# A change to a kernel

A Trainium2 kernel in raw Bass. Each change is traced through the code before it is run; then its result is given, and at the end why.

## The inputs

From the reference program:

~~~python
kernel_name = 'mk_conv_attn_hybrid_d4_conv_nhwc256_r2_5c16b1'
~~~

The reference program's inputs, by name, type and shape:

~~~text
x: float32 [1, 32, 32, 128]
L0_conv_qkv_w: float32 [384, 128]
L0_conv_qkv_b: float32 [384]
L0_conv_proj_w: float32 [128, 128]
L0_conv_proj_b: float32 [128]
L0_conv_rpb: float32 [8, 13, 13]
L1_conv_wq_proj: float32 [128, 128]
L1_conv_bq_proj: float32 [128]
L1_conv_wk_proj: float32 [128, 128]
L1_conv_bk_proj: float32 [128]
L1_conv_wv_proj: float32 [128, 128]
L1_conv_bv_proj: float32 [128]
L1_conv_wq_a: float32 [128, 128]
L1_conv_bq_a: float32 [128]
L1_conv_wk_a: float32 [128, 128]
L1_conv_bk_a: float32 [128]
L1_conv_wv_a: float32 [128, 128]
L1_conv_bv_a: float32 [128]
L1_conv_wo_a: float32 [128, 128]
L1_conv_bo_a: float32 [128]
L1_conv_conv_w: float32 [5, 5, 128, 128]
L1_conv_conv_b: float32 [128]
L1_conv_ln1_g: float32 [128]
L1_conv_ln1_b: float32 [128]
L1_conv_ln2_g: float32 [128]
L1_conv_ln2_b: float32 [128]
L2_attn_Wqkv: float32 [128, 384]
L2_attn_Wproj: float32 [128, 128]
L2_attn_bproj: float32 [128]
L2_ffn_Wr: float32 [128, 8]
L2_ffn_br: float32 [8]
L2_ffn_ln_g: float32 [8, 128]
L2_ffn_ln_b: float32 [8, 128]
L2_ffn_W1: float32 [8, 128, 512]
L2_ffn_b1: float32 [8, 512]
L2_ffn_W2: float32 [8, 512, 128]
L2_ffn_b2: float32 [8, 128]
L3_attn_W_q: float32 [128, 64]
L3_attn_W_k: float32 [128, 64]
L3_attn_W_v: float32 [128, 64]
L3_attn_W_o: float32 [64, 128]
L3_attn_b_o: float32 [128]
L3_ffn_gate_w: float32 [128, 8]
L3_ffn_gate_b: float32 [8]
L3_ffn_w1: float32 [8, 128, 512]
L3_ffn_b1: float32 [8, 512]
L3_ffn_w2: float32 [8, 512, 128]
L3_ffn_b2: float32 [8, 128]
~~~

## The kernel

This version passes the check below. Parts that the changes do not touch are left out, as marked.

~~~python
from contextlib import ExitStack
import concourse.bass as bass
from concourse import mybir
P = 128
IMG = 32
T = IMG * IMG // P
N = T * P
HALF = 512
F32 = mybir.dt.float32
F32R = mybir.dt.float32r
U32 = mybir.dt.uint32
U8 = mybir.dt.uint8
ALU = mybir.AluOpType
ACT = mybir.ActivationFunctionType
AX = mybir.AxisListType
# ... lines 16 to 18 left out
NH4, HD4 = 4, 32
# ... lines 20 to 24 left out
HEADS = T * NH8
# ... lines 26 to 30 left out
N0_ACT, N1_ACT = 2, 2
RADIUS = 32
U = 64
E = 8
FH = 512
FC = FH // P
# ... lines 37 to 44 left out
def act_copies(n, every):
    return n // every if every > 0 else n - n // -every
# ... lines 47 to 58 left out
KINDS = {
# ... lines 60 to 75 left out
    "stacked": [("n0_st", 16), ("n1_st", 16)],
    "values_turned_ps": [("n0_vt", T), ("n1_vt", T)],
    "values_copied": [("n0_vc", T), ("n1_vc", T)],
    "queries_split": [("n0_qm", T), ("n1_qm", T), ("n2_qm", T)],
# ... lines 80 to 93 stand in the diff
for _kind, _count in (("lg_ps", 2), ("lg", 1), ("ex", 1)):
    KINDS["expert_" + _kind] = [(f"m2_{_kind}", _count), (f"m3_{_kind}", _count)]
for _group in (("ln1", "nb", "nc", "nd"), ("ln2", "nn")):
    for _suffix, _count in (("norm", T), ("norm_st", T), ("norm_mv", T), ("var", 2), ("root", 2)):
        KINDS[f"{_group[0]}_{_suffix}_and_later"] = [(f"{x}_{_suffix}", _count) for x in _group]
for _suffix in ("q_ps", "k_ps", "v_ps", "q", "k", "v"):
    KINDS["attention_" + _suffix] = [(f"{x}_{_suffix}", 2) for x in ("n2", "n3")]
KINDS["attention_tps"] = [("na_tps", 2), ("nc_tps", 2)]
KINDS["attention_T"] = [("na_T", 2), ("nc_T", 2)]
PLACE = {name: (kind, sum(c for _, c in names[:i])) for kind, names in KINDS.items() for i, (name, _) in enumerate(names)}
# ... lines 104 to 110 left out
def build(nc, A, out):
    with ExitStack() as ctx:
# ... lines 113 to 115 left out
        def sb(name, shape, dt=F32):
            return ctx.enter_context(nc.sbuf_tensor(name, shape, dt))
        sems = {}
        def S(name):
            name = PLACE.get(name, (name, 0))[0]
            if name not in sems:
                sems[name] = ctx.enter_context(nc.semaphore(name))
            return sems[name]
        def at(name, k):
            return S(name), PLACE.get(name, (name, 0))[1] + k
        ps = ctx.enter_context(nc.psum_tensor("ps", [P, 8, HALF], F32))
        ident = sb("ident", [P, P])
# ... lines 128 to 132 left out
        neglo = sb("neglo", [P, 2])
        mask4 = sb("mask4", [P, NH4])
# ... lines 135 to 143 left out
        convw_low = over("convw_low", [P, 25, P])
        convw = sb("convw", [P, 25, P])
        late = sb("late", [P, 4 * P + 3 * U + 2 * E])
        w2a = late[:, 0:3 * P]
# ... lines 148 to 154 stand in the diff
        fb2 = sb("fb2", [E, P])
        onesr = sb("onesr", [P, P], F32R)
        rpbT = sb("rpbT", [33, NH8, REL + 2])
        cT = sb("cT", [P, N])
# ... lines 159 to 166 left out
        cmp_ = tabs[:, 0:HALF].rearrange("p (t i j) -> p t i j", t=T, i=E)
        cm2 = tabs[:, HALF:N].rearrange("p (t i j) -> p t i j", t=T, i=E)
# ... lines 169 to 174 left out
        nT = sb("nT", [P, N])
        KVP = (IMG + 4) ** 2
        kv_high = over("kv_high", [P, KVP])
        aT = sb("aT", [P, N])
        bT = sb("bT", [P, N])
# ... lines 180 to 182 left out
        oT = sb("oT", [P, N])
        aK = sb("aK", [P, T, P])
# ... lines 185 to 188 left out
        vaug1 = tabs[:, 7168 - T * (U + 1):7168].rearrange("p (t d) -> p t d", t=T)
        qst = fw1[:, :, :].rearrange("p e h -> p (e h)").rearrange("p (g n) -> p g n", g=4)
        kr = sb("kr", [P, 4, N], F32R)
        kfil = kr[:, :, :].rearrange("p a n -> p (a n)").rearrange("p (b g n) -> p b g n", b=2, g=4)
        kst = arena[:, 8 * HALF:8 * HALF + 4 * N].rearrange("p (g n) -> p g n", g=4)
        qr = sb("qr", [P, 2, NH8, P], F32R)
# ... lines 195 to 197 left out
        pS = arena[:, 0:4 * HALF].rearrange("p (a k) -> p a k", a=4)
        pT = sb("pT", [P, 8, HALF])
        oK = sb("oK", [P, 2, P])
        mx = sb("mx", [P, 2, 8])
        nmx = sb("nmx", [P, 16, 8])
        rs = sb("rs", [P, 2, 8])
# ... lines 204 to 221 left out
        rsm = sb("rsm", [P, T])
        kept = sb("kept", [P, T, E])
        before = sb("before", [P, T, E])
        before2 = sb("before2", [P, T, E])
# ... lines 226 to 231 stand in the diff
        places = cflat[:, 0:SLOTS]
        placecol = cflat[:, SLOTS:SLOTS + SC]
        placeoff = cflat[:, SLOTS + SC:SLOTS + SC + E]
        xpart = qr
        krf = kr[:, :, :].rearrange("p a n -> p (a n)")
        slot = sm
        slotd = krf[:, 2 * SLOTS:2 * SLOTS + N].rearrange("p (t n) -> p t n", t=T)
        slotrow = bT
# ... lines 240 to 242 left out
        qrf = qr[:, :, :, :].rearrange("p a h n -> p (a h n)")
# ... lines 244 to 258 left out
        def halves(t):
            return t[:, 0:HALF], t[:, HALF:N]
# ... lines 261 to 270 left out
        def copied(eng, name, m, every):
            if by_act(m, every):
                eng.wait_ge(*at(f"{name}_pta", act_copies(m + 1, every)))
            else:
                eng.wait_ge(*at(f"{name}_ptd", m + 1 - act_copies(m + 1, every)))
        block = ctx.enter_context(nc.Block())
        @block.sync
        def _(sp):
            sp.dma_start(xT[:, :], A["xT"]).then_inc(S("x_in"), 16)
            sp.dma_start(first[:, :], A["first"]).then_inc(S("first_in"), 16)
            sp.wait_ge(*at("rpb_zero", 1))
            sp.dma_start(rpbT[0:REL, :, :], A["rpbT"]).then_inc(S("rpb_in"), 16)
            sp.dma_start(rows[:, :], A["rows"].partition_broadcast(P)).then_inc(S("row_in"), 16)
# ... lines 284 to 290 stand in the diff
            sp.wait_ge(*at("n1_qm", T))
            sp.dma_start(fw1[:, :, :], A["m2_w1"]).then_inc(S("fw_in"), 16)
            for e in range(E):
                sp.wait_ge(*at("m2_w_high", e + 1))
                sp.wait_ge(*at("m2_w_low", e + 1))
                sp.dma_start(fw1[:, e, :], A["m3_w1"][:, e]).then_inc(S("fv_in"), 16)
                sp.wait_ge(*at("m2_fc2", 2 * (e + 1)))
                sp.dma_start(fw2[:, e, :, :], A["m3_w2"][:, e]).then_inc(S("fv_in"), 16)
            for i in range(2):
                sp.wait_ge(*at(f"y_ready_{i}", 1))
                sp.dma_start(out_v[:, 4 * i:4 * i + 4, :], aK[:, 4 * i:4 * i + 4, :]).then_inc(S("y_out"), 16)
            sp.wait_ge(*at("y_out", 2 * 16))
        @block.gpsimd
        def _(pool):
            link = Chain(pool, S("pool_chain"))
            def select(ap, pattern, base, mult, op=ALU.is_ge, fill=0.0):
                return pool.affine_select(out=ap, in_=ap, pattern=pattern, base=base, channel_multiplier=mult,
# ... lines 308 to 322 left out
            select(ident[:, :], [[-1, P]], 0, 1, ALU.not_equal, 1.0).then_inc(S("ident_ready"), 1)
# ... lines 324 to 344 left out
            pool.memset(neglo[64:128, 1:2], -1.0).then_inc(S("neglo_ready"), 1)
            pool.wait_ge(*at("neglo_ready", 1))
            def copy(dst, src):
                return pool.tensor_scalar(dst, src, 1.0, 0.0, ALU.mult, ALU.add)
            def round_parts(name):
                for u in range(16):
                    pool.wait_ge(*at(f"{name}_x", u + 1))
                    copy(pT[:, 4 + u % 4, :].bitcast(F32R), pT[:, u % 4, :]).then_inc(S(f"{name}_xh"), 1)
# ... lines 353 to 355 left out
            for layer, name in enumerate(("n0_q_b", "n1_q_b")):
                k = VEC[name][0]
                pool.tensor_scalar(qbias[:, layer, :], vcols[:, k:k + 4], HD8 ** -0.5, 0.0,
                                   ALU.mult, ALU.add).then_inc(S("q_bias"), 1)
# ... lines 360 to 365 left out
            link(select(mask4[:, :], [[-HD4, NH4]], 0, 1))
            link(select(mask4[:, :], [[HD4, NH4]], HD4 - 1, -1))
            pool.memset(vaug[:, :, :], 1.0).then_inc(S("ones_cols"), 1)
            pool.wait_ge(*at("ones_cols", 1))
            def small_consts():
# ... lines 371 to 373 left out
                link(pool.memset(band[:, :], 0.0))
                link(select(band[:, :], [[-1, P]], 0, 1, ALU.is_ge, NEG))
                link(select(band[:, :], [[1, P]], RADIUS, -1, ALU.is_ge, NEG))
# ... lines 377 to 382 stand in the diff
                        pool.wait_ge(*at(f"{name}_st", 16))
                    if name == "n1" and t == T - 1:
                        token_root("ln1", 0)
                    if t >= 2:
                        pool.wait_ge(*at(f"{name}_s", NH8 * (t - 1)))
                    pool.tensor_tensor(qr[:, t % 2, :, :].rearrange("p (g a) n -> p g a n", a=2),
                                       qst[:, :, P * t:P * t + P].unsqueeze(2).broadcast_to([P, 4, 2, P]),
                                       mask2[:, :].unsqueeze(1).unsqueeze(3).broadcast_to([P, 4, 2, P]),
                                       ALU.mult).then_inc(S(f"{name}_qm"), 1)
                    pool.wait_ge(*at(f"{name}_qm", t + 1))
                    if name == "n1":
                        if t >= 2:
                            pool.wait_ge(*at("n1_pv", 2 * (t - 1)))
# ... lines 396 to 398 left out
                        for j in range(KV):
                            r = pool.value_load(topi[t:t + 1, j:j + 1], min_val=0, max_val=T - 1)
                            pool.tensor_tensor(vfil[:, t % 2, j:j + 1, :], vaug[:, bass.ds(r, 1), :],
                                               ones[:, 0:1].unsqueeze(2).broadcast_to([P, 1, VW]),
                                               ALU.mult).then_inc(S("v_gathered"), 1)
                            pool.wait_ge(*at("v_gathered", KV * t + j + 1))
            def add_bias(i):
                v = aK[:, 4 * i:4 * i + 4, :]
                pool.wait_ge(*at("na_norm", 4 * i + 4))
                pool.tensor_tensor(v, v, row("L2_attn_bproj").unsqueeze(1).broadcast_to([P, 4, P]),
                                   ALU.add).then_inc(S("xb2_ready"), 1)
            def split_heads(name, src, mask, nh, scores, tiles=T):
                for t in range(tiles):
# ... lines 412 to 417 left out
                    pool.tensor_tensor(qm[:, t % 2, 0:nh, :],
                                       src[:, P * t:P * t + P].unsqueeze(1).broadcast_to([P, nh, P]),
                                       mask[:, :].unsqueeze(2).broadcast_to([P, nh, P]),
                                       ALU.mult).then_inc(S(f"{name}_qm"), 1)
# ... lines 422 to 426 left out
            pool.tensor_tensor(convw_low[:, :, :], convw[:, :, :], convw_high[:, :, :].bitcast(F32),
                               ALU.subtract).then_inc(S("conv_w_low"), 1)
            pool.wait_ge(*at("n0_sr", HEADS))
            pool.memset(kvpad[:, :, :], 0.0).then_inc(S("kvpad_zero"), 1)
            pool.memset(vaug1[:, :, U:U + 1], 1.0).then_inc(S("ones_cols"), 1)
# ... lines 432 to 435 left out
            for i in range(2):
                pool.tensor_tensor(kvpad[:, 2 + 16 * i:18 + 16 * i, 2:2 + IMG],
                                   halves(bT)[i].rearrange("p (r w) -> p r w", w=IMG),
                                   halves(cT)[i].rearrange("p (r w) -> p r w", w=IMG),
                                   ALU.add).then_inc(S("kvpad_ready"), 1)
            round_parts("n1")
            pool.wait_ge(*at("kv_high", 1))
            pool.tensor_tensor(kv_low, kvpad.rearrange("p r w -> p (r w)"), kv_high[:, :].bitcast(F32),
                               ALU.subtract).then_inc(S("kv_low"), 1)
# ... lines 445 to 454 left out
            def w_high(e):
                if e == 0:
                    pool.wait_ge(*at("fw_in", 32))
                if e >= 2:
                    pool.wait_ge(*at("m2_fc1", 8 * (e - 1)))
                copy(wpart2[:, e % 2, 0, :], fw1[:, e, :]).then_inc(S("m2_w_high"), 1)
# ... lines 461 to 464 left out
            for e in range(E):
                dst = (bT, cT)[e % 2]
# ... lines 467 to 470 left out
                pool.tensor_scalar(dst[:, :], nT[:, :], col("L2_ffn_ln_g", e), col("L2_ffn_ln_b", e),
                                   ALU.mult, ALU.add).then_inc(S("m2_xe"), 1)
                if 1 <= e < E - 1:
                    w_high(e + 1)
            def count(dst, pattern, mult):
                return pool.iota(dst, pattern, base=0, channel_multiplier=mult, allow_small_or_imprecise_dtypes=True)
            count(places, [[1, SLOTS]], 0).then_inc(S("places_ready"), 1)
            count(placecol, [[P, SC]], 1).then_inc(S("places_ready"), 1)
# ... lines 479 to 490 stand in the diff
            pool.tensor_tensor(xpart[:, 1, :, :], bK[:, :, :], xpart[:, 0, :, :].bitcast(F32), ALU.subtract).then_inc(S("x_low"), 1)
            pool.wait_ge(*at("m3_slot", 1))
            pool.tensor_tensor(slotd, ident[:, :].unsqueeze(1).broadcast_to([P, T, P]),
                               slot[:, :].unsqueeze(2).broadcast_to([P, T, P]), ALU.mult).then_inc(S("slot_diagonal"), 1)
            pool.wait_ge(*at("y_clean", 1))
            pool.tensor_tensor(aK[:, 0:4, :], aK[:, 0:4, :], cK[:, 0:4, :], ALU.add).then_inc(S("y_ready_0"), 1)
        @block.scalar
        def _(act):
            def evac2(dst, banks, ready, done, bias=None):
                for i in range(2):
                    act.wait_ge(*at(ready, i + 1))
                    if bias is None:
                        ins = act.activation(halves(dst)[i], ps[:, banks[i], :], ACT.Copy)
                    else:
                        ins = act.activation(halves(dst)[i], ps[:, banks[i], :], ACT.Identity, bias=bias)
                    ins.then_inc(S(done), 1)
            def turned_half(dst, bank, ready, done, i, rows=P):
                act.wait_ge(*at(ready, i + 1))
                act.activation(halves(dst)[i][0:rows], ps[0:rows, bank + i, :], ACT.Copy).then_inc(S(done), 1)
            def stack_parts(name, layer):
                for u in range(16):
# ... lines 512 to 515 left out
                    bias = qbias[:, layer, k:k + 1] if u % 2 else col(f"{name}_k_b", k)
                    act.activation(pT[:, u % 4, :], ps[:, u % 4, :], ACT.Identity, bias=bias,
                                   scale=HD8 ** -0.5 if u % 2 else 1.0).then_inc(S(f"{name}_x"), 1)
# ... lines 519 to 521 left out
            def evac_pT(name, m, w):
# ... lines 523 to 525 left out
                act.activation(pT[:, m % 8, 0:w], ps[:, 4 + m % 2, 0:w], ACT.Copy).then_inc(S(f"{name}_pta"), 1)
            def o_copy(name, t, bank, rows=P):
                act.wait_ge(*at(f"{name}_ot", t + 1))
                act.activation(oT[0:rows, P * t:P * t + P], ps[0:rows, bank, 0:P], ACT.Copy).then_inc(S(f"{name}_oT"), 1)
            def output_steps(name, s):
                t, r = divmod(s - O_COPY, NH8)
                if r == 0 and 0 <= t < T:
                    act.wait_ge(*at(f"{name}_pv", 2 * t + 2))
                    act.activation(vsb[:, :, :], ps[:, 6 + t % 2, 0:2 * P].rearrange("p (a n) -> p a n", a=2),
                                   ACT.Copy).then_inc(S(f"{name}_vc"), 1)
# ... lines 536 to 539 left out
            act.activation(convw_high[:, :, :], convw[:, :, :], ACT.Copy).then_inc(S("conv_w_high"), 1)
            for s in range(HEADS + N0_V + 17):
                n = s - N0_EXP
                if 0 <= n < HEADS:
# ... lines 544 to 546 left out
                    act.activation(v, v, ACT.Exp, bias=nmx[:, t, h:h + 1]).then_inc(S("n0_p"), 1)
# ... lines 548 to 560 left out
            for s in range(HEADS + N1_V + 17):
                n = s - N1_EXP
                if 0 <= n < HEADS:
                    act.wait_ge(*at("n1_nmx", n + 1))
                    if n >= 8:
                        act.wait_ge(*at("n1_pt", n - 7))
                    act.activation(pS8[:, n % 8, :], ps[:, n % N1_S, :], ACT.Exp,
                                   bias=nmx[:, n // NH8, n % NH8:n % NH8 + 1]).then_inc(S("n1_p"), 1)
# ... lines 569 to 577 left out
            for s in range(T + 6):
                if s < T:
                    act.wait_ge(*at("n2_nmx", s + 1))
                    for h in range(NH4):
                        v = pS[:, s % 4, P * h:P * h + P]
                        act.activation(v, v, ACT.Exp, bias=nmx[:, s, h:h + 1]).then_inc(S("n2_p"), 1)
# ... lines 584 to 587 left out
                if 0 <= t < T:
                    act.wait_ge(*at("n2_pt", t + 1))
                    if t >= 4:
                        act.wait_ge(*at("n2_pv", t - 3))
                    act.activation(pT[:, t % 4, :], ps[:, 2 + t % 2, :], ACT.Copy).then_inc(S("n2_pta"), 1)
            def router_exp(pre):
                act.wait_ge(*at(f"{pre}_lg", 1))
                act.activation(ex[:, :, :], lg[:, :, :], ACT.Exp).then_inc(S(f"{pre}_ex"), 1)
            def expert_layer(pre, func):
                def x_high(e):
                    if e >= 2:
                        act.wait_ge(*at("m2_fc1", 8 * (e - 1)))
                    act.activation(xpart2[:, e % 2, 0, :], nT[:, :], ACT.Identity, bias=col("L2_ffn_ln_b", e),
                                   scale=col("L2_ffn_ln_g", e)).then_inc(S("m2_x_high"), 1)
# ... lines 602 to 605 left out
                for e in range(E):
                    if 1 <= e < E - 1:
                        x_high(e + 1)
                    for c in range(2 * FC):
# ... lines 610 to 612 left out
                        act.activation(hid(e)[:, c // 2, HALF * (c % 2):HALF * (c % 2) + HALF], ps[:, c % 4, :], func,
                                       bias=col("L2_ffn_b1", FC * e + c // 2)
                                       ).then_inc(S(f"{pre}_h"), 1)
                    if e == 0:
                        for i in range(2):
                            act.wait_ge(*at(f"{pre}_cwt_ps", i + 1))
                            act.activation(cwT[:, HALF * i:HALF * i + HALF], ps[0:E, 4 + i, :],
                                           ACT.Copy).then_inc(S(f"{pre}_cwT"), 1)
            evac2(oT, (0, 1), "nb_tps", "nb_T")
            evac2(nT, (2, 3), "nn_tps", "m2_xT")
            expert_layer("m2", ACT.Gelu)
            for i in range(2):
# ... lines 625 to 646 stand in the diff
            act.wait_ge(*at("m3_gathered", T))
            for c in (0, 2):
                w = min(HALF, SLOTS - HALF * c)
                act.activation(xg[:, HALF * c:HALF * c + w], ps[:, c, 0:w], ACT.Copy).then_inc(S("m3_xg_act"), 1)
                if c == 0:
                    act.wait_ge(*at("slotrow_ps", 1))
                    act.activation(slotrow[:, :].rearrange("p (a n) -> p a n", a=2), ps[:, 6:8, :],
                                   ACT.Copy).then_inc(S("slotrow"), 1)
            def turned_high(g):
                act.wait_ge(*at("m3_turned_ps", g + 1))
                k0, k1 = TURNS[g]
                act.activation(ypart[:, 0, k0:k1, :], ps[:, 1 + g % 2, 0:P * (k1 - k0)].rearrange("p (k c) -> p k c", c=P),
                               ACT.Copy).then_inc(S("m3_high"), 1)
            for e in range(E):
                for c in range(FC):
# ... lines 662 to 664 left out
                    act.activation(hid3(e)[:, c, :], ps[:, 3 + 2 * (e % 2) + c // 2, CAP * (c % 2):CAP * (c % 2) + CAP],
                                   ACT.Relu, bias=col("L3_ffn_b1", FC * e + c)).then_inc(S("m3_h"), 1)
# ... lines 667 to 671 left out
            for i in range(2):
                act.wait_ge(*at("m3_combined", 15 + 5 * i))
                act.activation(halves(cT)[i], ps[:, 3 + i, :], ACT.Copy).then_inc(S("m3_outT"), 1)
        @block.tensor
        def _(pe):
            def mm(dst, lhsT, rhs, start=True, stop=True):
                return pe.matmul(dst, lhsT, rhs, start=start, stop=stop, skip_group_check=True)
            def turn4(bank, srcs, cols=P, rows=P):
                for j, src in enumerate(srcs):
                    ins = pe.transpose(ps[0:rows, bank, cols * j:cols * j + cols], src, ident[0:cols, 0:cols])
                return ins
            def product(ready, banks, w, src, rows=P):
                for i in range(2):
                    mm(ps[0:rows, banks[i], :], w, halves(src)[i]).then_inc(S(ready), 1)
# ... lines 686 to 690 left out
            def tokens_to_channels(ready, banks, src, norm):
                for i in range(2):
                    pe.wait_ge(*at(norm, 4 * i + 4))
                    turn4(banks[i], [src[:, 4 * i + j, :] for j in range(4)]).then_inc(S(ready), 1)
# ... lines 695 to 895 left out
            def experts(pre, x_ready, w_ready):
# ... lines 897 to 919 left out
                for e in range(E):
# ... lines 921 to 932 left out
                    if e == 0:
                        pe.wait_ge(*at(f"{pre}_cw", 1))
                        for i in range(2):
                            for j in range(4):
                                ins = pe.transpose(ps[0:E, 4 + i, P * j:P * j + P], cw[:, 4 * i + j, :], ident[:, :])
# ... lines 938 to 942 left out
            router("m2", 0, 4, oT, "nb_T", range(0, 4))
            tokens_to_channels("nn_tps", (2, 3), cK, "nn_norm")
            router("m2", 0, 4, oT, "nb_T", range(4, T))
# ... lines 946 to 950 left out
                    pe.wait_ge(*at(name, e + 1))
            experts("m2", m2_parts, m2_w)
            pe.wait_ge(*at("w3_in", 16))
# ... lines 954 to 999 stand in the diff
            mm(ps[:, 3, 0:T * E], upper[:, :], rank[:, :, :], stop=False)
            pe.wait_ge(*at("m3_before", 2))
            mm(ps[:, 3, E:T * E], ones[:, :], before[:, 0:T - 1, :], start=False).then_inc(S("m3_pos"), 1)
            pe.wait_ge(*at("x_high", 1))
            pe.wait_ge(*at("x_low", 1))
            cuts = [(c, HALF * c, min(HALF * c + HALF, SLOTS)) for c in range(3)]
            for t in range(T):
                pe.wait_ge(*at("m3_hot_ready", t + 1))
                for a in range(2):
                    for c, k0, k1 in cuts:
                        ins = mm(ps[:, c, 0:k1 - k0], xpart[:, a, t, :], hot(t)[:, k0:k1],
# ... lines 1011 to 1024 left out
            def m3_turn(g):
# ... lines 1026 to 1029 left out
                turn4(1 + g % 2, [yT[:, P * k:P * k + P] for k in range(k0, k1)]).then_inc(S("m3_turned_ps"), 1)
            def m3_out_turn(i):
                pe.wait_ge(*at("m3_outT", i + 1))
                turn4(5 + i, [halves(cT)[i][:, P * j:P * j + P] for j in range(4)]).then_inc(S("m3_out_ps"), 1)
# ... lines 1034 to 1075 left out
        def _(dve):
# ... lines 1077 to 1094 left out
            def stats_of(name, src, t):
                dve.bn_stats(st[:, NORMS.index(name) % 3, t, :], src[:, t, :]).then_inc(S(f"{name}_norm_st"), 1)
            def mean_of(name, t):
                k = NORMS.index(name) % 3
                dve.wait_ge(*at(f"{name}_norm_st", t + 1))
                dve.bn_aggr(mv[:, k, t, :], st[:, k, t, :]).then_inc(S(f"{name}_norm_mv"), 1)
                if t % 4 == 3:
                    dve.wait_ge(*at(f"{name}_norm_mv", t + 1))
                    dve.tensor_scalar(ve[:, k, t - 3:t + 1], mv[:, k, t - 3:t + 1, 1], 1e-5, None,
                                      ALU.add).then_inc(S(f"{name}_var"), 1)
# ... lines 1105 to 1151 left out
            def evac_values(ready, done, banks, dst, bias=None, halves_of=(0, 1)):
                for i in halves_of:
                    dve.wait_ge(*at(ready, i + 1))
                    d = dst(i)
                    w = d.shape[1] * d.shape[2] * d.shape[3]
                    src = ps[:, banks[i], 0:w].rearrange("p (t h d) -> p t h d", t=4, h=d.shape[2])
                    if bias is None:
                        ins = dve.tensor_copy(d, src)
                    else:
                        ins = dve.tensor_tensor(d, src, bias.rearrange("p (h d) -> p h d", d=HD8).unsqueeze(1)
                                                .broadcast_to(list(d.shape)), ALU.add)
                    ins.then_inc(S(done), 1)
# ... lines 1164 to 1175 left out
            def normalise(name, t, bank, nh, hd, step=None):
                step = step or hd + 1
                o = ps[:, bank, 0:nh * step].rearrange("p (h d) -> p h d", h=nh)
                if t >= 2:
                    dve.wait_ge(*at(f"{name}_ot", t - 1))
                link(dve.reciprocal(rs[:, t % 2, 0:nh], o[:, :, hd]))
                dve.tensor_tensor(oK[:, t % 2, 0:nh * hd].rearrange("p (h d) -> p h d", h=nh), o[:, :, 0:hd],
                                  rs[:, t % 2, 0:nh].unsqueeze(2).broadcast_to([P, nh, hd]),
                                  ALU.mult).then_inc(S(f"{name}_o"), 1)
# ... lines 1185 to 1275 left out
            for s in range(HEADS + N1_V + 17):
# ... lines 1277 to 1294 left out
                if s < HEADS:
                    dve.wait_ge(*at("n1_s", s + 1))
                    dve.tensor_reduce(nmx[:, s // NH8, s % NH8:s % NH8 + 1], ps[:, s % N1_S, :], AX.X, ALU.max,
                                      negate=True).then_inc(S("n1_nmx"), 1)
# ... lines 1299 to 1363 left out
            def router_logits(pre, k, bank):
# ... lines 1365 to 1368 left out
                dve.tensor_tensor(lg[:, :, :], lg[:, :, :], over_experts(lm[:, :]), ALU.subtract).then_inc(S(f"{pre}_lg"), 1)
# ... lines 1370 to 1379 left out
            def x_low(e):
                if e >= 2:
                    dve.wait_ge(*at("m2_fc1", 8 * (e - 1)))
                dve.wait_ge(*at("m2_xe", e + 1))
                dve.wait_ge(*at("m2_x_high", e + 1))
                dve.tensor_tensor(xpart2[:, e % 2, 1, :], (bT, cT)[e % 2][:, :], xpart2[:, e % 2, 0, :].bitcast(F32),
                                  ALU.subtract).then_inc(S("m2_x_low"), 1)
            def w_low(e):
                dve.wait_ge(*at("m2_w_high", e + 1))
                dve.tensor_tensor(wpart2[:, e % 2, 1, :], fw1[:, e, :], wpart2[:, e % 2, 0, :].bitcast(F32),
                                  ALU.subtract).then_inc(S("m2_w_low"), 1)
            def accumulate(pre, acc):
                for e in range(E):
# ... lines 1393 to 1395 left out
                    for t in range(T):
# ... lines 1397 to 1400 left out
                        dve.scalar_tensor_tensor(acc[:, t, :], ps[:, 4 + 2 * (e % 2) + t // 4, P * (t % 4):P * (t % 4) + P],
                                                 cw[:, t, e:e + 1], acc[:, t, :],
                                                 ALU.mult, ALU.add).then_inc(S(f"{pre}_acc"), 1)
# ... lines 1404 to 1420 left out
            link(dve.scalar_tensor_tensor(ex[:, :, :], rank[:, :, :], 2.0, ex[:, :, :], ALU.is_lt, ALU.mult))
            link(dve.tensor_reduce(sm[:, :], ex[:, :, :], AX.X, ALU.add))
            link(dve.reciprocal(rsm[:, :], sm[:, :]))
            dve.tensor_tensor(cw[:, :, :], ex[:, :, :], over_experts(rsm[:, :]), ALU.mult).then_inc(S("m2_cw"), 1)
            for i in range(2):
                dve.wait_ge(*at("m2_b2_ps", i + 1))
                v = aK[:, 4 * i:4 * i + 4, :]
                dve.tensor_tensor(v, ps[:, 6 + i, :].rearrange("p (t c) -> p t c", t=4), v, ALU.add).then_inc(S("m2_b2"), 1)
            dve.wait_ge(*at("m2_b2", 2))
            accumulate("m2", aK)
            dve.wait_ge(*at("m2_acc", T * E))
# ... lines 1432 to 1468 stand in the diff
            router_logits("m3", 1, 2)
            link(dve.tensor_scalar(kept[:, :, :], lg[:, :, :], 0.0, None, ALU.is_ge))
            link(dve.tensor_tensor(cm2, kept[:, :, :].unsqueeze(2).broadcast_to([P, T, E, E]), tril, ALU.mult))
            link(dve.tensor_reduce(cw[:, :, :], cm2, AX.X, ALU.add))
            dve.scalar_tensor_tensor(rank[:, :, :], cw[:, :, :], 1.0, kept[:, :, :], ALU.is_lt, ALU.mult).then_inc(S("m3_hot"), 1)
            dve.wait_ge(*at("m3_hot", 1))
            link(dve.tensor_tensor(before[:, 1:T, :], rank[:, 1:T, :], rank[:, 0:T - 1, :], ALU.add))
            link(dve.tensor_copy(before[:, 0, :], rank[:, 0, :]))
            link(dve.tensor_tensor(before2[:, 2:T, :], before[:, 2:T, :], before[:, 0:T - 2, :], ALU.add))
            link(dve.tensor_copy(before2[:, 0:2, :], before[:, 0:2, :]))
            dve.tensor_tensor(before[:, 4:T, :], before2[:, 4:T, :], before2[:, 0:4, :], ALU.add).then_inc(S("m3_before"), 1)
            dve.tensor_copy(before[:, 0:4, :], before2[:, 0:4, :]).then_inc(S("m3_before"), 1)
            dve.wait_ge(*at("m3_ex", 1))
            link(dve.tensor_reduce(sm[:, :], ex[:, :, :], AX.X, ALU.add))
            link(dve.reciprocal(rsm[:, :], sm[:, :]))
# ... lines 1484 to 1492 left out
            dve.tensor_scalar(slot[:, :], slot[:, :], -1.0, None, ALU.add).then_inc(S("m3_slot"), 1)
# ... lines 1494 to 1499 left out
            dve.tensor_copy(xg[:, HALF:2 * HALF], ps[:, 1, :]).then_inc(S("m3_xg_dve"), 1)
# ... lines 1501 to 1507 left out
            def turned_low(g):
                dve.wait_ge(*at("m3_high", g + 1))
                k0, k1 = TURNS[g]
                dve.tensor_tensor(ypart[:, 1, k0:k1, :], ps[:, 1 + g % 2, 0:P * (k1 - k0)].rearrange("p (k c) -> p k c", c=P),
                                  ypart[:, 0, k0:k1, :].bitcast(F32), ALU.subtract).then_inc(S("m3_low"), 1)
            made = 0
            for e in range(E):
# ... lines 1515 to 1518 left out
                dve.tensor_scalar(yT[:, CAP * e:CAP * e + CAP], ps[:, 0 if e % 2 else 7, 0:CAP], col("L3_ffn_b2", e), 0.5,
                                  ALU.add, ALU.mult).then_inc(S("m3_y"), 1)
# ... lines 1521 to 1589 left out
~~~

## The check

Each version is built for the chip and then run in the instruction-level simulator with its race detector on. The run must end, and the outputs must be finite and agree with the reference within bounds. A version can fail by a data race, a semaphore race, a deadlock, NaN or inf, wrong values, a read of memory that it has not written, or a refusal by the build. The simulator fills memory that was never written with NaN and refuses most reads of bytes that still belong to an earlier tile. The race detector takes semaphore waits and drains, with what follows from them, as order. Queue order serves between TensorE's matmuls and transposes, except in the row-tile case below; on another engine it does not order a compute instruction's write after an earlier compute instruction's read, whatever the distance. It also counts as data races, when nothing orders them, two engines on one PSUM bank and 32-partition quadrant, reads included; two matmuls from different row tiles of one tiling mode into one bank and quadrant; and two Pool instructions in which different Q7 cores both read or both write the same 16 partitions, the cores being counted from each operand's start partition. A wait on an engine's compute instruction covers its earlier compute instructions. Most reads of SBUF or PSUM bytes last written under another tensor's name are refused, padding included.

## Change 1, to the kernel above

~~~diff
--- before.py
+++ after.py
@@ -80,14 +80,14 @@
     "scores_ps": [("n0_s", HEADS), ("n1_s", HEADS), ("n2_s", T * NH4), ("n3_s", T)],
     "scores_read": [("n0_sr", HEADS), ("n2_sr", T)],
     "row_maxima": [("n0_nmx", 2 * T), ("n1_nmx", HEADS), ("n2_nmx", T), ("n3_nmx", T)],
-    "probabilities": [("n0_p", HEADS), ("n1_p", HEADS), ("n2_p", T * NH4), ("n3_p", T)],
-    "turned_p_ps": [("n0_pt", HEADS), ("n1_pt", HEADS), ("n2_pt", T), ("n3_pt", 2 * T)],
-    "turned_p_act": [("n0_pta", act_copies(HEADS, N0_ACT)), ("n1_pta", act_copies(HEADS, N1_ACT)), ("n2_pta", T), ("n3_pta", T)],
-    "turned_p_dve": [("n0_ptd", HEADS - act_copies(HEADS, N0_ACT)), ("n1_ptd", HEADS - act_copies(HEADS, N1_ACT)), ("n3_ptd", T)],
-    "with_values_ps": [("n0_pv", HEADS // 4), ("n1_pv", HEADS // 4), ("n2_pv", T), ("n3_pv", T)],
-    "output": [("n0_o", T), ("n1_o", T), ("n2_o", T), ("n3_o", T)],
-    "turned_output_ps": [("n0_ot", T), ("n1_ot", T), ("n2_ot", T), ("n3_ot", T)],
-    "turned_output": [("n0_oT", T), ("n1_oT", T), ("n2_oT", T), ("n3_oT", T)],
+    "probabilities": [("n0_p", HEADS), ("n1_p", HEADS), ("n2_p", T * NH4), ("n3_p", 2 * T)],
+    "turned_p_ps": [("n0_pt", HEADS), ("n1_pt", HEADS), ("n2_pt", T)],
+    "turned_p_act": [("n0_pta", act_copies(HEADS, N0_ACT)), ("n1_pta", act_copies(HEADS, N1_ACT)), ("n2_pta", T)],
+    "turned_p_dve": [("n0_ptd", HEADS - act_copies(HEADS, N0_ACT)), ("n1_ptd", HEADS - act_copies(HEADS, N1_ACT))],
+    "with_values_ps": [("n0_pv", HEADS // 4), ("n1_pv", HEADS // 4), ("n2_pv", T), ("n3_pv", 2 * T)],
+    "output": [("n0_o", T), ("n1_o", T), ("n2_o", T)],
+    "turned_output_ps": [("n0_ot", T), ("n1_ot", T), ("n2_ot", T)],
+    "turned_output": [("n0_oT", T), ("n1_oT", T), ("n2_oT", T), ("n3_oT", 4)],
     "projected_ps": [("n0_proj", T), ("n1_proj", T), ("n2_proj", T), ("n3_proj", T)],
     "residual_added": [("n0_add", T), ("n1_add", T), ("n2_add", T), ("n3_add", T)],
 }
@@ -148,7 +148,8 @@
         w2p = late[:, 3 * P:4 * P]
         w3q = late[:, 4 * P:4 * P + 3 * U].rearrange("p (a u) -> p a u", a=3)
         rout = late[:, 4 * P + 3 * U:].rearrange("p (a e) -> p a e", a=2)
-        w3o = sb("w3o", [U, P])
+        w3o = sb("w3o", [U + 1, P + 1])
+        w3qk = sb("w3qk", [P, 2, 2, U])
         fw1 = sb("fw1", [P, E, FH])
         convw_high = over("convw_high", [P, 25, P])
         fw2 = sb("fw2", [P, E, FC, P])
@@ -226,6 +227,8 @@
         lmask = sb("lmask", [P, T], U8)
         nanm = sb("nanm", [P, T, P], U8)
         fills = sb("fills", [P, 1, P])
+        q_high, k_stack, q_low, k_high = (kr[:, i, :] for i in range(4))
+        k_masked = qr[:, :, :, :].rearrange("p b h n -> p (b h n)")
         xpart2 = kr[:, :, :].rearrange("p (b a) n -> p b a n", b=2)
         wpart2 = qr[:, :, :, :].rearrange("p b (a c) n -> p b a (c n)", a=2)
         cflat = convw[:, :, :].rearrange("p k c -> p (k c)")
@@ -284,7 +287,7 @@
             sp.dma_start(w1[:, :, :], A["w1"]).then_inc(S("w1_in"), 16)
             sp.dma_start(convw[:, :, :], A["convw"]).then_inc(S("conv_in"), 16)
             sp.dma_start(late[:, :], A["late"]).then_inc(S("late_in"), 16)
-            sp.dma_start(w3o[:, :], A["w3o"]).then_inc(S("w3_in"), 16)
+            sp.dma_start(w3o[0:U, 0:P], A["w3o"]).then_inc(S("w3_in"), 16)
             sp.dma_start(fb2[:, :], A["fb2"]).then_inc(S("fb2_in"), 16)
             sp.wait_ge(*at("conv_ps", 2))
             sp.dma_start(fw2[:, :, :, :], A["m2_w2"]).then_inc(S("fw_in"), 16)
@@ -377,6 +380,10 @@
                 link(pool.memset(tril8[:, :, :], 1.0))
                 link(select(tril8[:, :, :], [[1, E], [-1, E]], -1, 0))
                 link(pool.memset(fills[:, :, :], 0.0))
+                link(pool.memset(w3o[0:U, P:P + 1], 0.0))
+                link(pool.memset(w3o[U:U + 1, 0:P], 0.0))
+                pool.memset(w3o[U:U + 1, P:P + 1], 1.0).then_inc(S("w3_sums"), 1)
+                pool.wait_ge(*at("w3_sums", 1))
             def split_stacks(name):
                 for t in range(T):
                     if t == 0:
@@ -479,12 +486,22 @@
             count(placeoff, [[CAP, E]], 0).then_inc(S("places_ready"), 1)
             copy(onesr[:, :], ones[:, :]).then_inc(S("places_ready"), 1)
             pool.wait_ge(*at("places_ready", 4))
+            pool.wait_ge(*at("late_in", 16))
+            copy(w3qk[:, :, :, :], w3q[:, 0:2, :].unsqueeze(2).broadcast_to([P, 2, 2, U])).then_inc(S("w3_twice"), 1)
+            pool.wait_ge(*at("w3_twice", 1))
+            pool.wait_ge(*at("m2_fc1", 8 * E))
+            pool.memset(k_high[U:U + 1, :].bitcast(F32), 1.0).then_inc(S("n3_ones"), 1)
+            pool.wait_ge(*at("n3_ones", 1))
             token_roots("nc")
             for t in range(0, T, 4):
                 v = aK[:, t:t + 4, :]
                 pool.wait_ge(*at("nc_norm", t + 4))
                 link(pool.tensor_tensor(v, v, row("L3_attn_b_o").unsqueeze(1).broadcast_to([P, 4, P]), ALU.add))
                 pool.tensor_tensor(v, v, bK[:, t:t + 4, :], ALU.add).then_inc(S("xb3_ready"), 1)
+            for i in range(2):
+                pool.wait_ge(*at("n3_k", i + 1))
+                copy(halves(k_high)[i][0:U], halves(k_stack)[i][0:U].bitcast(F32)).then_inc(S("n3_k_high"), 1)
+                pool.wait_ge(*at("n3_k_high", i + 1))
             token_roots("nd")
             pool.wait_ge(*at("nd_norm", T))
             pool.wait_ge(*at("x_high", 1))
@@ -625,22 +642,29 @@
                 turned_half(nT, 0, "nc_tps", "nc_T", i)
             for i in range(2):
                 act.wait_ge(*at("n3_q_ps", i + 1))
-                act.activation(halves(bT)[i][0:U], ps[U:2 * U, 2 + i, :], ACT.Copy).then_inc(S("n3_k"), 1)
-            for s in range(T + 3):
-                if s < T:
-                    act.wait_ge(*at("n3_nmx", s + 1))
-                    if s >= 2:
-                        act.wait_ge(*at("n3_pt", 2 * (s - 1)))
-                    act.activation(pS[:, 2 * (s % 2):2 * (s % 2) + 2, :], ps[:, 2 * (s % 2):2 * (s % 2) + 2, :], ACT.Exp,
-                                   bias=nmx[:, s, 0:1]).then_inc(S("n3_p"), 1)
-                if s >= 3:
-                    o_copy("n3", s - 3, 6 + (s - 3) % 2, U)
-                t = s - 1
-                if 0 <= t < T:
-                    act.wait_ge(*at("n3_pt", 2 * t + 2))
-                    if t >= 2:
-                        act.wait_ge(*at("n3_pv", t - 1))
-                    act.activation(pT[:, 2 * (t % 2) + 1, :], ps[:, 5, :], ACT.Copy).then_inc(S("n3_pta"), 1)
+                act.activation(halves(q_high)[i], ps[:, 2 + i, :], ACT.Copy, scale=U ** -0.5).then_inc(S("n3_q_high"), 1)
+                act.wait_ge(*at("n3_k_ps", i + 1))
+                act.activation(halves(k_masked)[i], ps[:, 4 + i, :], ACT.Copy, scale=neglo[:, 1:2]).then_inc(S("n3_k_masked"), 1)
+            def maxima_row(i):
+                act.wait_ge(*at("n3_row_ps", i + 1))
+                act.activation(halves(q_low)[i][U:U + 1], ps[0:1, 7, :], ACT.Copy).then_inc(S("n3_row"), 1)
+            def turned_sums(u):
+                act.wait_ge(*at("n3_pv", T * (u // 2 + 1)))
+                act.activation(oT[0:U + 1, 2 * P * u:2 * P * u + 2 * P], ps[0:U + 1, 6 + u // 2, 2 * P * (u % 2):2 * P * (u % 2) + 2 * P],
+                               ACT.Copy).then_inc(S("n3_oT"), 1)
+            maxima_row(0)
+            for g in range(2 * T):
+                act.wait_ge(*at("n3_st", g + 1))
+                if g >= T:
+                    act.wait_ge(*at("n3_pv", g - T + 1))
+                act.activation(pT[:, g % T, :], ps[:, 4 + g % 2, :], ACT.Exp).then_inc(S("n3_p"), 1)
+                if g == 5:
+                    maxima_row(1)
+                if g == 10:
+                    turned_sums(0)
+                    turned_sums(1)
+            turned_sums(2)
+            turned_sums(3)
             evac2(nT, (0, 1), "nd_tps", "nd_T")
             act.activation(xpart[:, 0, :, :], bK[:, :, :], ACT.Copy).then_inc(S("x_high"), 1)
             router_exp("m3")
@@ -954,46 +978,72 @@
             pe.wait_ge(*at("m2_acc", T * E))
             channels_half("nc", 0)
             channels_half("nc", 1)
+            pe.wait_ge(*at("w3_twice", 1))
             for i in range(2):
                 pe.wait_ge(*at("nc_T", i + 1))
-                mm(ps[:, 2 + i, :], w3q[:, 0:2, :].rearrange("p a u -> p (a u)"), halves(nT)[i]).then_inc(S("n3_q_ps"), 1)
+                for a, name in enumerate(("n3_q_ps", "n3_k_ps")):
+                    mm(ps[:, 2 + 2 * a + i, :], w3qk[:, a, :, :].rearrange("p r u -> p (r u)"), halves(nT)[i]).then_inc(S(name), 1)
             for i in range(2):
                 values_half("n3", i, w3q[:, 2, :], U)
+            def n3_scores(t):
+                if t >= 2:
+                    pe.wait_ge(*at("n3_nmx", t - 1))
+                for i in range(2):
+                    mm(ps[:, 2 * (t % 2) + i, :], q_high[:, P * t:P * t + P], halves(k_stack)[i], stop=False)
+                    ins = mm(ps[:, 2 * (t % 2) + i, :], q_low[0:U, P * t:P * t + P], halves(k_stack)[i][0:U], start=False)
+                ins.then_inc(S("n3_s"), 1)
+            def n3_maxima_row(i):
+                pe.wait_ge(*at("n3_nmx", 4 * i + 4))
+                if i:
+                    pe.wait_ge(*at("n3_row", 1))
+                for j in range(4):
+                    ins = mm(ps[0:1, 7, P * j:P * j + P], nmx[:, 4 * i + j, 0:1], ident[:, :])
+                ins.then_inc(S("n3_row_ps"), 1)
+            def n3_turned_scores(g):
+                i, j = divmod(g, T)
+                if j == 0:
+                    pe.wait_ge(*at("n3_row", i + 1))
+                if g >= 2:
+                    pe.wait_ge(*at("n3_p", g - 1))
+                mm(ps[:, 4 + g % 2, :], k_stack[:, P * j:P * j + P], halves(q_high)[i], stop=False)
+                mm(ps[:, 4 + g % 2, :], k_high[0:U + 1, P * j:P * j + P], halves(q_low)[i][0:U + 1],
+                   start=False).then_inc(S("n3_st"), 1)
+            def n3_with_values(g):
+                i, j = divmod(g, T)
+                pe.wait_ge(*at("n3_p", g + 1))
+                mm(ps[0:U + 1, 6 + i, :], vaug1[:, j, :], pT[:, j, :], start=j == 0, stop=j == T - 1).then_inc(S("n3_pv"), 1)
+            def n3_project(t):
+                pe.wait_ge(*at("n3_oT", t // 2 + 1))
+                if t < 4:
+                    pe.wait_ge(*at("n3_nmx", T))
+                else:
+                    pe.wait_ge(*at("n3_add", t - 3))
+                mm(ps[:, t % 4, 0:P + 1], oT[0:U + 1, P * t:P * t + P], w3o[:, :]).then_inc(S("n3_proj"), 1)
+            pe.wait_ge(*at("n3_q_high", 2))
             pe.wait_ge(*at("n3_q", 2))
             pe.wait_ge(*at("n3_k", 2))
+            for t in range(5):
+                n3_scores(t)
+            n3_maxima_row(0)
+            n3_scores(5)
             pe.wait_ge(*at("n3_v", 2))
-            for s in range(T + 4):
-                if s < T:
-                    if s >= 2:
-                        pe.wait_ge(*at("n3_p", s - 1))
-                    for i in range(2):
-                        ins = mm(ps[:, 2 * (s % 2) + i, :], aT[0:U, P * s:P * s + P], bT[0:U, HALF * i:HALF * i + HALF])
-                    ins.then_inc(S("n3_s"), 1)
-                t = s - 2
-                if 0 <= t < T:
-                    pe.wait_ge(*at("n3_ptd", t + 1))
-                    pe.wait_ge(*at("n3_pta", t + 1))
-                    if t >= 2:
-                        pe.wait_ge(*at("n3_add", t - 1))
-                    for k in range(T):
-                        ins = mm(ps[:, 6 + t % 2, 0:U + 1], pT[:, 2 * (t % 2) + k // 4, P * (k % 4):P * (k % 4) + P],
-                                 vaug1[:, k, :], start=k == 0, stop=k == T - 1)
-                    ins.then_inc(S("n3_pv"), 1)
-                t = s - 3
-                if 0 <= t < T:
-                    pe.wait_ge(*at("n3_o", t + 1))
-                    pe.transpose(ps[0:U, 6 + t % 2, 0:P], oK[:, t % 2, 0:U], ident[:, :]).then_inc(S("n3_ot"), 1)
-                t = s - 1
-                if 0 <= t < T:
-                    pe.wait_ge(*at("n3_p", t + 1))
-                    for i in range(2):
-                        if t >= 1:
-                            pe.wait_ge(*at("n3_pta" if i else "n3_ptd", t))
-                        turn4(4 + i, [pS[:, 2 * (t % 2) + i, P * j:P * j + P] for j in range(4)]).then_inc(S("n3_pt"), 1)
-                t = s - 3
-                if 0 <= t < T:
-                    pe.wait_ge(*at("n3_oT", t + 1))
-                    mm(ps[:, 6 + t % 2, 0:P], oT[0:U, P * t:P * t + P], w3o[:, :]).then_inc(S("n3_proj"), 1)
+            pe.wait_ge(*at("n3_k_high", 2))
+            pe.wait_ge(*at("n3_ones", 1))
+            pe.wait_ge(*at("w3_sums", 1))
+            for g in range(2 * T + 2):
+                if g < 2 * T:
+                    n3_turned_scores(g)
+                if g in (1, 3):
+                    n3_scores(6 + g // 2)
+                if g >= 2:
+                    n3_with_values(g - 2)
+                if g == 5:
+                    n3_maxima_row(1)
+                if g == 13:
+                    for t in range(4):
+                        n3_project(t)
+            for t in range(4, T):
+                n3_project(t)
             tokens_to_channels("nd_tps", (0, 1), bK, "nd_norm")
             router("m3", 1, 2, nT, "nd_T", range(T))
             pe.wait_ge(*at("m3_hot", 1))
@@ -1432,37 +1482,27 @@
             normalise_half("nc", aK, bK, 0)
             normalise_half("nc", aK, bK, 1)
             for i in range(2):
-                dve.wait_ge(*at("n3_q_ps", i + 1))
-                dve.tensor_scalar(aT[0:U, HALF * i:HALF * i + HALF], ps[0:U, 2 + i, :], U ** -0.5, None,
-                                  ALU.mult).then_inc(S("n3_q"), 1)
-            evac_values("n3_v_ps", "n3_v", (6, 7), lambda i: vaug1[:, 4 * i:4 * i + 4, 0:U].unsqueeze(2))
+                dve.wait_ge(*at("n3_q_high", i + 1))
+                dve.scalar_tensor_tensor(halves(q_low)[i][0:U], ps[0:U, 2 + i, :], U ** -0.5,
+                                         halves(q_high)[i][0:U].bitcast(F32), ALU.mult, ALU.subtract).then_inc(S("n3_q"), 1)
+                dve.wait_ge(*at("n3_k_masked", i + 1))
+                dve.tensor_tensor(halves(k_stack)[i], ps[:, 4 + i, :], halves(k_masked)[i].bitcast(F32),
+                                  ALU.add).then_inc(S("n3_k"), 1)
+            for t in range(T):
+                dve.wait_ge(*at("n3_s", t + 1))
+                dve.tensor_reduce(nmx[:, t, 0:1], ps[:, 2 * (t % 2):2 * (t % 2) + 2, :], AX.XY, ALU.max,
+                                  negate=True).then_inc(S("n3_nmx"), 1)
+                if t == 1:
+                    evac_values("n3_v_ps", "n3_v", (6, 7), lambda i: vaug1[:, 4 * i:4 * i + 4, 0:U].unsqueeze(2))
             dve.wait_ge(*at("xb3_ready", 2))
-            for s in range(T + 4):
-                if s < T:
-                    dve.wait_ge(*at("n3_s", s + 1))
-                    dve.tensor_reduce(nmx[:, s, 0:1], ps[:, 2 * (s % 2):2 * (s % 2) + 2, :], AX.XY, ALU.max,
-                                      negate=True).then_inc(S("n3_nmx"), 1)
-                t = s - 2
-                if 0 <= t < T:
-                    dve.wait_ge(*at("n3_pv", t + 1))
-                    normalise("n3", t, 6 + t % 2, 1, U)
-                t = s - 1
-                if 0 <= t < T:
-                    dve.wait_ge(*at("n3_pt", 2 * t + 1))
-                    if t >= 2:
-                        dve.wait_ge(*at("n3_pv", t - 1))
-                    dve.tensor_copy(pT[:, 2 * (t % 2), :], ps[:, 4, :]).then_inc(S("n3_ptd"), 1)
-                t = s - 4
-                if 0 <= t < T:
-                    dve.wait_ge(*at("n3_add", t + 1))
-                    stats_of("nd", aK, t)
-                t = s - 3
-                if 0 <= t < T:
-                    dve.wait_ge(*at("n3_proj", t + 1))
-                    dve.tensor_tensor(aK[:, t, :], ps[:, 6 + t % 2, 0:P], aK[:, t, :], ALU.add).then_inc(S("n3_add"), 1)
-                t = s - 4
-                if 0 <= t < T:
-                    mean_of("nd", t)
+            for t in range(T):
+                dve.wait_ge(*at("n3_proj", t + 1))
+                link(dve.reciprocal(rs[:, t % 2, 0:1], ps[:, t % 4, P:P + 1]))
+                dve.scalar_tensor_tensor(aK[:, t, :], ps[:, t % 4, 0:P], rs[:, t % 2, 0:1], aK[:, t, :],
+                                         ALU.mult, ALU.add).then_inc(S("n3_add"), 1)
+                dve.wait_ge(*at("n3_add", t + 1))
+                stats_of("nd", aK, t)
+                mean_of("nd", t)
             dve.wait_ge(*at("n3_add", T))
             for i in range(2):
                 normalise_half("nd", aK, bK, i)
~~~

### Trace

1. Diff in order.
   - KINDS: n3_p becomes 2T, n3_pv 2T, n3_oT 4. n3_pt, n3_pta, n3_ptd, n3_o and n3_ot go.
   - w3o grows to [65,129]. w3qk [128,2,2,64] is new.
   - Views q_high, k_stack, q_low, k_high = kr[:,0..3]. k_masked lies over qr.
   - sp: w3o DMA narrowed to [0:64,0:128].
   - Pool: three w3o memsets, the w3qk copy, ones in k_high row 64, k_high copies.
   - Act: q_high, k_masked, maxima rows, 16 exps, four turned sums.
   - PE: q on banks 2,3 and k on 4,5, scores on 0-3, row on 7, turned scores on 4,5, values product on 6,7, projection on 0-3.
   - DVE: q_low, k_stack, maxima, reciprocal with fused add.

2. KINDS. The n3 entries are last in each list, so no other offset moves. Increments: n3_p 16, n3_pv 16, n3_oT 4, which match. n3_k_ps takes offset 2 in attention_k_ps; n2_k_ps shares that kind, and its increments are in left-out lines. n3_k is now incremented by DVE; its waits are for 3 and 4, long after the n2 phase. New names such as n3_st and n3_row get semaphores of their own, nine in all. The total cannot be formed here.

3. w3o. Who writes each byte? The DMA writes rows 0-63, columns 0-127. Pool writes column 128 of rows 0-63, then row 64 columns 0-127, then row 64 column 128. The regions are disjoint, each memset is linked, and the last is waited on through `w3_sums`. PE waits `w3_in` 16 and `w3_sums` 1. Every byte is written.

4. w3qk. Pool waits `late_in`, copies, then waits `w3_twice`; PE waits `w3_twice`. Each weight is repeated for output partitions 0-63 and 64-127. The source is [P,2,2,64] with one zero step, the same shape as the destination. Growth is 1024 bytes plus a few, and the SBUF total cannot be formed.

5. Does overwriting kr or qr race with m2? kr is xpart2 and qr is wpart2, read by PE for fc1. Pool's ones memset waits `m2_fc1` 8*E = 64. Act's first writes wait `n3_q_ps` and `n3_k_ps`, incremented by PE after all of m2. DVE follows act. Closed.

6. Split values. `neglo` column 1 is memset to -1 on 64:128; zero on the lower rows is presumed from a left-out line. k_masked is 0 below and -round(k) above. `k_stack = k + k_masked` gives round(k) below and k-round(k) above. q_high holds round(q/8) on both halves, q_low the remainder on 0:64. Score = q_high·(k_high+k_low) + q_low·k_high. Correct to the dropped low-low term.

7. Banks 2-5. Act reads bank 2, then DVE reads it after `n3_q_high` 1; act reads bank 4, then DVE after `n3_k_masked` 1. In the second trip act has bank 3 or 5 while DVE has 2 or 4, so no meeting. PE waits `n3_q_high` 2, `n3_q` 2 and `n3_k` 2 before scores; earlier banks 4,5 readers of m2 are covered by `m2_acc` 64.

8. Scores. t=0 uses banks 0,1 and t=1 banks 2,3. t=2 waits nmx 1, t=4 waits 3. maxima_row(0) waits nmx 4; scores(5) waits 4; scores(6), at g=1, waits 5; scores(7), at g=3, waits 6. DVE nmx t needs n3_s t+1, always issued earlier. The evacuation at t==1 needs only n3_v_ps, queued before the scores. No cycle. The K=64 product and the K=128 product both start at row 0, so they are not two row tiles of one mode.

9. Bank 7. Could the row matmul meet DVE's read of values? nmx 4 follows the evacuation on DVE, and the wait covers it. Four start matmuls clear bits, not data, per the Trainium skill's PSUM page, and none accumulates. Row 1 waits nmx 8 and `n3_row` 1. with_values(8), the first to write bank 7, is issued at g=10, after turned_scores(8) waited `n3_row` 2. Closed.

10. Row 64 of the operands. Act writes q_low row 64 from ps[0:1,7]; Pool sets k_high row 64 to 1.0. The K=65 product adds -max for each query. Rounding of the maximum to F32R scales numerator and sum alike. Both rows are written before the read: `n3_row`, `n3_ones`, `n3_k_high` 2. DVE writes q_low partitions 0-63 only.

11. The memset writes `k_high[U:U+1, :].bitcast(F32)`, and the matmul reads it as F32R. Is that refused? onesr is made by a copy of ones instead, which hints at a rule on producers of F32R data. The value 1.0 needs no rounding. The Trainium skill does not say; this remains a builder risk.

12. Turned loop. g=0 bank 4, g=1 bank 5, g=2 bank 4 after n3_p 1 (exp 0). g=8: `n3_row` 2 and n3_p 7. g=15: n3_p 14. Act g=8 waits n3_pv 1 before overwriting pT[:,0]; PE issues that at g=2. Act g=5 waits `n3_row_ps` 2, issued by PE at g=5, after it needed only p 4. Act g=10 waits pv 8, issued at PE g=9, then reads bank 6 while PE writes 7. Last, turned_sums(2), (3) wait pv 16, reached at g=17.

13. Projection. At g=13 PE needs oT 1,1,2,2, given by act at g=10, with nmx 8. t=4 waits add 1, so bank 0 has been read; t=7 waits add 4. Add 1 needs proj 1 and, before the loop, `xb3_ready` 2. Nothing cycles. oT is rewritten after pv 8, behind PE's old reads.

14. DVE tail. Column 128 is the sum, because vaug1 column 64 is ones and w3o[64,128] is 1. Reciprocal is linked; the fused op has one PSUM tensor, an SBUF scalar and SBUF aK. rs slot reuse is behind the `n3_add` wait. `xb3_ready` 2 precedes the loop. Removed waits on n3_pt and n3_o have no remaining users.

15. Pool core sharing. The row-64 memset begins at partition 64; before it `w3_twice` is waited, after it `n3_ones`. Other neighbours begin at 0. For act `Copy` with a [P,1] scale, ACTIVATE computes func(scale*in+bias) with pointer operands, per the ScalarE page; PSUM to SBUF is legal.

16. Reuse later: x_high overwrites qr after `nd_tps`, which follows every n3 read; slotd comes later still. No fault is found. The riskiest access is the F32 memset of k_high row 64, ordered by `pool.wait_ge(*at("m2_fc1", 8 * E))` and PE's `n3_ones` wait; what remains is the builder's view of it and unseen totals. The forecast is a pass.

Verdict before the run: it passes the check (chance of passing: 75 in 100).

### Result

The version passed the check. It also gave the right result on a Trainium2 chip.

## Why change 1 passed

A near version failed with a data race:

~~~text
RaceCondition: Serialization hazard (Pool instruction with Q7 core 0 writing SBUF partitions 64-79 then Pool instruction with Q7 core 4 writing SBUF partitions 64-79): the earlier instruction is Pool instruction #72 and engine Pool is only synchronized with Pool instructions through #71 when the current instruction issues; two Q7 cores both reading, or both writing, the same 16 SBUF partitions at the same time can corrupt data and hang the Pool engine (seen on trn2 hardware). Make the Pool engine wait for the earlier instruction's completion before it issues the current one.
Earlier instruction:
[cut]
~~~

From that version to this one:

~~~diff
--- before.py
+++ after.py
@@ -384,4 +384,5 @@
                 link(pool.memset(w3o[U:U + 1, 0:P], 0.0))
                 pool.memset(w3o[U:U + 1, P:P + 1], 1.0).then_inc(S("w3_sums"), 1)
+                pool.wait_ge(*at("w3_sums", 1))
             def split_stacks(name):
                 for t in range(T):
@@ -488,6 +489,8 @@
             pool.wait_ge(*at("late_in", 16))
             copy(w3qk[:, :, :, :], w3q[:, 0:2, :].unsqueeze(2).broadcast_to([P, 2, 2, U])).then_inc(S("w3_twice"), 1)
+            pool.wait_ge(*at("w3_twice", 1))
             pool.wait_ge(*at("m2_fc1", 8 * E))
             pool.memset(k_high[U:U + 1, :].bitcast(F32), 1.0).then_inc(S("n3_ones"), 1)
+            pool.wait_ge(*at("n3_ones", 1))
             token_roots("nc")
             for t in range(0, T, 4):
@@ -499,4 +502,5 @@
                 pool.wait_ge(*at("n3_k", i + 1))
                 copy(halves(k_high)[i][0:U], halves(k_stack)[i][0:U].bitcast(F32)).then_inc(S("n3_k_high"), 1)
+                pool.wait_ge(*at("n3_k_high", i + 1))
             token_roots("nd")
             pool.wait_ge(*at("nd_norm", T))
~~~

The easiest place to break was the order among Pool instructions. The settled rule is that the Q7 cores count from an operand's start partition, and the check calls two cores writing the same 16 partitions a data race when nothing orders them. The memset of `w3o[U:U + 1, P:P + 1]` starts at partition 64, so core 0 serves 64-79. A following full-height operand starting at 0 gives those partitions to core 4. The added `pool.wait_ge(*at("w3_sums", 1))` separates them.

The near version's message states exactly this: core 0 writing 64-79, then core 4, with Pool synchronized only through #71 when #72 mattered. #72 is likely the last `w3o` memset: the `link` on the memset before it would account for #71. The message is cut, so the pair is not named.

The `k_high[U:U + 1, :]` memset is the same case. `pool.wait_ge(*at("w3_twice", 1))` guards it against the full-height `w3qk` copy before it, where core 4 comes first, and `pool.wait_ge(*at("n3_ones", 1))` against what follows. Removing only one of these waits was not run. The `n3_k_high` wait follows a copy on 0-63 starting at 0, which cannot supply core 0 on 64-79.

The trace in hindsight. Step 15 came closest: it applied the core-sharing rule to the `k_high` memset and named `w3_twice` and `n3_ones`. It left out the `w3o` memsets, two of which also start at 64, and its "Other neighbours begin at 0" takes in `token_roots`, whose body is left out.
Step 3 is false in "each memset is linked": two of the three are in `link`; the third increments `w3_sums`. It mentions the wait on it but not its purpose.
The result settles step 11's doubt about the F32 memset read as F32R, the unformed SBUF and semaphore totals of steps 2 and 4, and step 6's presumed zero in `neglo`. Step 16 named PE's `n3_ones` wait and Pool's on `m2_fc1`, not Pool's waits on its own instructions.

To carry over. When a change adds a Pool instruction whose operand starts at a nonzero partition, list the Pool instructions before and after it and check that a completion wait or an explicit drain separates any pair in which different cores, counted from each start, write (or read) the same 16 partitions.
